# A change to a kernel

A Trainium2 kernel in raw Bass for eight cores. Each change is traced through the code before it is run; then its result is given, and at the end why.

## The inputs

From the reference program:

~~~python
kernel_name = 'mk_xattn_ffn_d2_seqx_r8_9bd6ae'
~~~

The reference program's inputs, by name, type and shape, before any split over the cores:

~~~text
x: float32 [16, 256, 128]
ctx_1024: float32 [16, 1601, 128]
mask_BxSxS2_ik1: int32 [16, 256, 1601]
mask_BxS_ik0: int32 [16, 256]
L0_xattn_Wq: float32 [16, 128, 8]
L0_xattn_bq: float32 [16, 8]
L0_xattn_Wk: float32 [16, 128, 8]
L0_xattn_bk: float32 [16, 8]
L0_xattn_Wv: float32 [16, 128, 8]
L0_xattn_bv: float32 [16, 8]
L0_xattn_Wo: float32 [128, 128]
L0_xattn_bo: float32 [128]
L0_ffn_gate_w: float32 [128, 4]
L0_ffn_gate_b: float32 [4]
L0_ffn_dp_w1: float32 [128, 64]
L0_ffn_dp_b1: float32 [64]
L0_ffn_dp_w2: float32 [64, 1]
L0_ffn_dp_b2: float32 [1]
L0_ffn_ew1: float32 [4, 128, 256]
L0_ffn_eb1: float32 [4, 256]
L0_ffn_ew2: float32 [4, 256, 128]
L0_ffn_eb2: float32 [4, 128]
L1_xattn_Wq: float32 [128, 1024]
L1_xattn_Wkv: float32 [128, 2048]
L1_xattn_Wout: float32 [1024, 128]
L1_xattn_bout: float32 [128]
L1_ffn_Wr: float32 [128, 16]
L1_ffn_Wg: float32 [16, 128, 64]
L1_ffn_Wu: float32 [16, 128, 64]
L1_ffn_Wd: float32 [16, 64, 128]
L1_ffn_Sg: float32 [128, 128]
L1_ffn_Su: float32 [128, 128]
L1_ffn_Sd: float32 [128, 128]
~~~

## The kernel

This version passes the check below. Parts that the changes do not touch are left out, as marked.

~~~python
from contextlib import ExitStack
import numpy as np
import concourse.bass as bass
from concourse import mybir
F32 = mybir.dt.float32
F16 = mybir.dt.float16
BF16 = mybir.dt.bfloat16
I32 = mybir.dt.int32
ALU = mybir.AluOpType
ACT = mybir.ActivationFunctionType
AX = mybir.AxisListType
P = 128
BANK = 512
# ... lines 14 to 28 left out
class Jobs:
# ... lines 30 to 34 left out
    def bank(self, job):
        return self.place[job] % self.banks
    def filled(self, job):
        return self.place[job] + 1
# ... lines 39 to 54 left out
def keep_warm(nc, bank, rows, columns, n):
    for _ in range(n):
        nc.tensor.matmul(bank, rows, columns, start=True, stop=True)
class Layernorm:
    def __init__(self, nc, ctx, sh, tag, split, turned=None, xn=None, x16=None):
        self.nc, self.sh, self.split, self.x16, self.whole = nc, sh, split, x16, x16 is None
# ... lines 61 to 76 left out
        self.s_out = ctx.enter_context(nc.semaphore(f"{tag}_xnT_ready"))
    def vector(self, dve):
        nc, sh = self.nc, self.sh
# ... lines 80 to 89 left out
    def vector_out(self, dve):
        nc, sh = self.nc, self.sh
# ... lines 92 to 95 left out
        if self.whole:
            dve.wait_ge(self.s_turned, 1)
            nc.vector.tensor_copy(sh.xnT[:, :], self.turned).then_inc(self.s_out, 1)
# ... lines 99 to 108 left out
    def scalar_out(self, act):
        if self.split:
            act.wait_ge(self.s_turned, 1)
            self.nc.scalar.activation(self.x16[0][:, :], self.turned, ACT.Copy).then_inc(self.s_hi, 1)
def cross_attention_0(nc, sh, a, B, SQ):
    ctx_in, mask_in = a["ctx_1024"], a["mask_BxSxS2_ik1"]
    Wq, bq, Wk, bk, Wv, bv, Wo, bo = (a["L0_xattn_" + n] for n in ("Wq", "bq", "Wk", "bk", "Wv", "bv", "Wo", "bo"))
    SK = ctx_in.shape[1]
    H, D, DK = Wq.shape
    G, HG, CP = 4, 4, 4
    KT = tiles(SK)
    NT = len(KT)
    CH = tiles(SK, BANK)
    NC = len(CH)
    U = G * NT
    UNITS = B * U
    QT = SQ // P
    TT = sh.TT
    assert HG * CP * DK == P and H == G * HG and H * DK == P and QT == 2 and B == 2
    INNER = a["L1_xattn_Wq"].shape[1]
    TB = BANK // P
    SLOTS, SCORES, LAG, PV_LAG, AHEAD = 5, 5, 2, 4, 2
    W = HG * DK
    K0_PLACED = tuple((c,) for c in range(NC))
    lead_in = [("ctxT", 0, 0), ("bias",), ("k", 0, 0), ("q", 0, 0), ("mask", 0, 0), ("ctxT", 0, 1)]
# ... lines 134 to 152 left out
    order = lead_in + [j for u in range(UNITS) for j in at[u]] + [("y", B - 1)]
    jobs = Jobs([(j, "act" if j[:2] == ("ctxT", 0) and j[2] else "dve") for j in order], 2)
# ... lines 155 to 162 left out
    with ExitStack() as ctx:
        def sb(name, shape, dt=F32):
            return ctx.enter_context(nc.sbuf_tensor("a0_" + name, shape, dt))
        def ps(name, shape, dt=F32):
            return ctx.enter_context(nc.psum_tensor("a0_" + name, shape, dt))
        def sem(name):
            return ctx.enter_context(nc.semaphore("a0_" + name))
# ... lines 170 to 205 left out
        score = [ps(f"score{i}", [P, HG // 2, SQ]) for i in range(SCORES)]
        attn_acc = ps("attn_acc", [P, 2, SQ])
        bank = [ps(f"bank{i}", [P, BANK]) for i in range(2)]
# ... lines 209 to 228 left out
        s_filled = sem("bank_filled")
        s_emptied = {"dve": sem("bank_emptied_dve"), "act": sem("bank_emptied_act")}
# ... lines 231 to 239 left out
        s_pv = sem("pv_done")
# ... lines 241 to 245 left out
        def wait_emptied(eng, job):
            who, count = jobs.emptied(job)
            eng.wait_ge(s_emptied[who], count)
# ... lines 249 to 267 left out
        late.append((sh.b_out1[:, :], all_partitions(a["L1_xattn_bout"], D)))
        late.append((mask1_i[:, :], a["mask_BxS_ik0"].rearrange("b (q p) -> p (b q)", p=P)))
        @block.sync
        def _(sp):
            WHOLE = SK // P
            def load_ctx(b):
                sp.dma_start(ctx_rows[:, 0:TB, :], ctx_in[b, 0:BANK, :].rearrange("(t p) d -> p t d", p=P)).then_inc(s_ctx_head, 16)
            def load_ctx_rest(b):
                sp.dma_start(ctx_rows[:, TB:WHOLE, :],
                             ctx_in[b, BANK:WHOLE * P, :].rearrange("(t p) d -> p t d", p=P)).then_inc(s_ctx, 16)
# ... lines 278 to 293 left out
            load_mask(0, slice(0, BANK), s_mask_head)
# ... lines 295 to 298 left out
            load_mask(0, slice(BANK, SK), s_mask)
            for n, chunks in enumerate(K0_PLACED):
# ... lines 301 to 306 left out
                if n == len(K0_PLACED) - 2:
                    sp.wait_ge(s_filled, jobs.filled(("ctxT", 0, NC - 1)))
# ... lines 309 to 314 left out
            sp.wait_ge(s_fill, NC)
            load_mask(1, slice(0, BANK), s_mask_head)
            load_mask(1, slice(BANK, SK), s_mask)
# ... lines 318 to 320 left out
            wait_emptied(sp, ("k", 1, NC - 1))
# ... lines 322 to 332 left out
        def _(pool):
# ... lines 334 to 356 left out
            def scaled_v(n):
                b, u = divmod(n, U)
                g, t = divmod(u, NT)
                r, slot = KT[t][1], n % SLOTS
                if g == 0 and t % 4 == 0:
                    wait_emptied(pool, ("v", b, t // 4))
                if n >= SLOTS:
                    pool.wait_ge(s_pv, n - SLOTS + 1)
# ... lines 365 to 401 left out
            def split_ctx(b, c):
                w = slice(CH[c][0], CH[c][0] + CH[c][1])
                return halves([x[:, w] for x in sh.ctx16[b]], ctxT[b][:, w])
            def split_w1(pair, src, k):
                w = slice(k * BANK, (k + 1) * BANK)
# ... lines 407 to 423 left out
            for b in range(B):
                for c in range(NC):
# ... lines 426 to 428 left out
            for pair, src, scale in ((sh.wk1, wkv1_in[:, 0:INNER], True), (sh.wv1, wkv1_in[:, INNER:], False),
                                     (sh.wq1, wq1_in[:, :], True)):
                if scale:
                    preparations.append(scaled(src))
                for k in range(INNER // BANK):
                    preparations += split_w1(pair, src, k)
            assert len(preparations) <= U
            pool.wait_ge(s_const, 1)
            place_q(("q", 0, 0))
            pool.wait_ge(s_zero, SLOTS)
            for n in range(UNITS):
                b, u = divmod(n, U)
                scaled_v(n)
                for job in at[n + 1] if n + 1 < UNITS else []:
# ... lines 443 to 446 left out
                if n == U:
                    pool.wait_ge(s_late, 16 * len(late))
                    wait_emptied(pool, ("ctxT", B - 1, NC - 1))
                if 0 <= n - U < len(preparations):
                    preparations[n - U]()
        @block.tensor
        def _(pe):
            def project(b, groups):
                out = bank[jobs.bank(("y", b))]
                for g in groups:
                    pe.wait_ge(s_att, b * G + g + 1)
                    for q in range(QT):
                        mm = nc.tensor.matmul(out[:, q * P:(q + 1) * P], attn[:, g, q * P:(q + 1) * P],
                                              wo_T[:, g, :], start=(q == 0 and g == 0), stop=(g == G - 1),
                                              skip_group_check=True)
                return mm
            def job(j, groups_done=0):
                if jobs.free(j):
                    who, count = jobs.free(j)
                    pe.wait_ge(s_emptied[who], count)
                bk_ = bank[jobs.bank(j)]
                if j[0] == "ctxT":
                    _, b, c = j
                    pe.wait_ge(*((s_ctx, 16 * CTX_DMAS * (b + 1)) if c else (s_ctx_head, 16 * (b + 1))))
                    for t in range(4 * c, min(4 * c + 4, NT)):
                        r = KT[t][1]
                        mm = nc.tensor.transpose(bk_[:, (t % 4) * P:(t % 4) * P + r], ctx_rows[0:r, t, :],
                                                 sh.ident[0:r, 0:r])
                elif j[0] == "mask":
                    _, b, c = j
                    turned = bk_[:, :].bitcast(BF16)
                    pe.wait_ge(s_fill, b * NC + c + 1)
                    for t in range(4 * c, min(4 * c + 4, NT)):
                        s0, r = KT[t]
                        for q in range(QT):
                            at_ = (t % 4) * SQ + q * P
                            mm = nc.tensor.transpose(turned[0:r, at_:at_ + P], fill[:, q, s0:s0 + r], sh.ident_bf[:, :])
                elif j[0] == "q":
                    _, b, g = j
                    pe.wait_ge(s_wq_rows, G)
                    pe.wait_ge(ln.s_out, 1)
                    mm = nc.tensor.matmul(bk_[:, 0:SQ], wq_rows[:, g, :, :].rearrange("d c w -> d (c w)"),
                                          sh.xnT[:, b * SQ:(b + 1) * SQ], start=True, stop=True)
                elif j[0] == "bias":
                    pe.wait_ge(s_bq, 1)
                    mm = nc.tensor.transpose(bk_[:, 0:G], bq_rows[:, :, :].rearrange("g c w -> g (c w)"), sh.ident[0:G, 0:G])
                elif j[0] == "k":
# ... lines 494 to 497 left out
                    mm = nc.tensor.matmul(bk_[:, 0:r], w_in[:, 1, :, :].rearrange("d h k -> d (h k)"),
                                          ctxT[b][:, s0:s0 + r], start=True, stop=True)
                elif j[0] == "v":
# ... lines 501 to 503 left out
                    for t in range(4 * c, min(4 * c + 4, NT)):
                        s0, r = KT[t]
                        mm = nc.tensor.matmul(bk_[0:r, (t % 4) * P:(t % 4 + 1) * P], ctxT[b][:, s0:s0 + r],
                                              w_in[:, 2, :, :].rearrange("p h k -> p (h k)"), start=True, stop=True)
                elif j[0] == "wo":
                    pe.wait_ge(s_wide, 1 + G)
                    for g in range(G):
                        mm = nc.tensor.transpose(bk_[:, g * P:(g + 1) * P],
                                                 wo_wide[:, g, :, :].rearrange("p h k -> p (h k)"), sh.ident[:, :])
                elif j[0] == "y":
                    _, b = j
                    wait_emptied(pe, ("wo",))
                    mm = project(b, range(groups_done, G))
                mm.then_inc(s_filled, 1)
            def scores(n):
                b, u = divmod(n, U)
                g, t = divmod(u, NT)
                s0, r = KT[t]
# ... lines 522 to 525 left out
                elif t == 0:
# ... lines 527 to 529 left out
                for half in range(2):
                    w = 2 * n + half
                    if w >= SCORES:
                        pe.wait_ge(s_exp, w - SCORES + 1)
                    o = score[w % SCORES][0:r, :, :]
                    nc.tensor.matmul(o, k_op[b][g][:, s0:s0 + r], q_op[b][g][:, 2 * half:2 * half + 2, :],
# ... lines 536 to 539 left out
            def pv(n):
                b, u = divmod(n, U)
                g, t = divmod(u, NT)
                r = KT[t][1]
                pe.wait_ge(s_vn, n + 1)
                if t == 0 and n:
                    pe.wait_ge(s_att, b * G + g)
                for i in range(HG):
                    mm = nc.tensor.matmul(attn_acc[32 * i:32 * i + 32, g % 2, :], vn[n % SLOTS][0:r, i, :],
                                          e[n % SLOTS][0:r, i, :], start=(t == 0), stop=(t == NT - 1))
                mm.then_inc(s_pv, 1)
            pe.wait_ge(s_id, 3)
            keep_warm(nc, attn_acc[:, 0, 0:P], sh.ident_bf[:, :], sh.ident_bf[:, :], 20)
            job(lead_in[0])
            keep_warm(nc, attn_acc[:, 0, 0:P], sh.ident_bf[:, :], sh.ident_bf[:, :], 8)
            ln.tensor(pe)
            for j in lead_in[1:]:
                job(j)
            keep_warm(nc, attn_acc[:, 0, 0:P], sh.ident_bf[:, :], sh.ident_bf[:, :], 22)
            for n in range(AHEAD):
                scores(n)
            for n in range(UNITS):
                if n >= AHEAD:
                    scores(n)
                for j in at[n]:
                    job(j)
                if n >= PV_LAG:
                    pv(n - PV_LAG)
            for n in range(UNITS - PV_LAG, UNITS):
                pv(n)
                if n == UNITS - PV_LAG:
                    who, count = jobs.free(("y", B - 1))
                    pe.wait_ge(s_emptied[who], count)
                    wait_emptied(pe, ("wo",))
                    project(B - 1, range(G - 1))
            keep_warm(nc, score[0][:, 0, 0:P], sh.ident_bf[:, :], sh.ident_bf[:, :], 10)
            job(("y", B - 1), groups_done=G - 1)
            keep_warm(nc, score[0][:, 0, 0:P], sh.ident_bf[:, :], sh.ident_bf[:, :], 16)
# ... lines 578 to 588 left out
        def _(act):
# ... lines 590 to 592 left out
            def empty(j):
                if j in hi_by["act"]:
                    act.wait_ge(s_filled, jobs.filled(j))
# ... lines 596 to 601 left out
                    nc.scalar.activation(high_part(j), bank[jobs.bank(j)][:, 0:N], ACT.Identity,
                                         bias=bias).then_inc(s_hi["act"], 1)
                elif jobs.emptied(j)[0] == "act":
                    s0, r = CH[j[2]]
                    act.wait_ge(s_filled, jobs.filled(j))
                    nc.scalar.activation(ctxT[j[1]][:, s0:s0 + r], bank[jobs.bank(j)][:, 0:r],
                                         ACT.Copy).then_inc(s_emptied["act"], 1)
            for j in lead_in:
                empty(j)
            for n in range(UNITS):
                for j in at[n - 1] if n else []:
                    empty(j)
                r = KT[n % U % NT][1]
                if n >= SLOTS:
                    act.wait_ge(s_pv, n - SLOTS + 1)
                for i in range(HG):
# ... lines 618 to 620 left out
                    ex = nc.scalar.activation(e[n % SLOTS][0:r, i, :], score[w % SCORES][0:r, i % 2, :], ACT.Exp,
                                              bias=neg_max[n % SLOTS][0:r, i:i + 1],
                                              accum_out=total[n % SLOTS][0:r, i:i + 1])
# ... lines 624 to 627 left out
        def _(dve):
# ... lines 629 to 633 left out
            def fill_chunk(b, c):
                s0, r = CH[c]
                dve.wait_ge(*((s_mask, 16 * (b + 1)) if c else (s_mask_head, 16 * (b + 1))))
                if b and c == 0:
                    dve.wait_ge(s_filled, jobs.filled(("mask", b - 1, NC - 1)))
                nc.vector.tensor_scalar(fill[:, :, s0:s0 + r], mask_i[:, :, s0:s0 + r], 0.0, MASK_FILL,
                                        ALU.is_equal, ALU.mult).then_inc(s_fill, 1)
            def empty(j):
                if jobs.emptied(j)[0] != "dve":
                    return
                bk_ = bank[jobs.bank(j)]
                dve.wait_ge(s_filled, jobs.filled(j))
                if j[0] == "ctxT":
                    s0, r = CH[j[2]]
                    ins = nc.vector.tensor_copy(ctxT[j[1]][:, s0:s0 + r], bk_[:, 0:r])
                elif j[0] == "mask":
                    _, b, c = j
                    turned = bk_[:, :].bitcast(BF16)
                    lo, hi_ = 4 * c, min(4 * c + 4, NT)
                    r = KT[hi_ - 1][1]
                    if b:
                        dve.wait_ge(s_score, 2 * ((b - 1) * U + NT * (G - 1) + hi_))
                    ins = nc.vector.tensor_copy(fillT[0:r, lo:hi_, :],
                                                turned[0:r, 0:(hi_ - lo) * SQ].rearrange("p (t q) -> p t q", q=SQ))
                elif j[0] == "v":
                    _, b, c = j
                    lo, hi_ = 4 * c, min(4 * c + 4, NT)
                    r = KT[hi_ - 1][1]
                    if b:
                        dve.wait_ge(s_vn, (b - 1) * U + NT * (G - 1) + hi_)
                    ins = nc.vector.tensor_tensor(v[0:r, lo:hi_, :], bk_[0:r, 0:(hi_ - lo) * P].rearrange("p (t d) -> p t d", d=P),
                                                  bv_all[0:r, :].unsqueeze(1).to_broadcast([r, hi_ - lo, P]), ALU.add)
                elif j[0] == "bias":
                    ins = nc.vector.tensor_copy(bq_cols[:, :], bk_[:, 0:G])
                elif j[0] in "qk":
                    bias, N = bias_of(j)
                    hi = high_part(j)
                    if j in hi_by["dve"]:
                        target_free(dve, j)
                        nc.vector.tensor_scalar(hi, bk_[:, 0:N], bias, None, ALU.add).then_inc(s_hi["dve"], 1)
                    wait_hi(dve, j)
                    def rest(dst, rows):
                        return nc.vector.scalar_tensor_tensor(out=dst, in0=bk_[rows, 0:N], scalar=bias[rows, :], in1=hi[rows, :],
# ... lines 677 to 682 left out
                elif j[0] == "wo":
                    ins = nc.vector.tensor_copy(wo_T[:, :, :], bk_[:, :].rearrange("p (g d) -> p g d", g=G))
                elif j[0] == "y":
                    ins = nc.vector.tensor_tensor(yb[:, :, :], bk_[:, 0:QT * P].rearrange("p (q d) -> p q d", q=QT),
                                                  bo_all[:, :].unsqueeze(1).to_broadcast([P, QT, P]), ALU.add)
                ins.then_inc(s_emptied["dve"], 1)
                if j[0] == "y":
                    add_to_resid(j)
            def add_to_resid(j):
                b = j[1]
                wait_emptied(dve, j)
                x = sh.resid[:, b * QT:(b + 1) * QT, :]
                nc.vector.tensor_tensor(x, x, yb[:, :, :], ALU.add).then_inc(s_y, 1)
                dve.wait_ge(s_y, b * (1 + QT) + 1)
                for q in range(b * QT, (b + 1) * QT):
                    nc.vector.bn_stats(sh.stats[:, q, :], sh.resid[:, q, :]).then_inc(s_y, 1)
            def maximum(n):
                r = KT[n % U % NT][1]
                for w in (2 * n, 2 * n + 1):
                    dve.wait_ge(s_score, w + 1)
                    nc.vector.tensor_reduce(neg_max[n % SLOTS][0:r, w % 2 * 2:w % 2 * 2 + 2],
                                            score[w % SCORES][0:r, :, :], AX.X, ALU.max,
                                            negate=True).then_inc(s_max, 1)
            def reciprocal(n):
                r, slot = KT[n % U % NT][1], n % SLOTS
                dve.wait_ge(s_exp, 2 * n + 2)
                if n >= SLOTS:
                    dve.wait_ge(s_vn, n - SLOTS + 1)
                nc.vector.reciprocal(recip[slot][0:r, :], total[slot][0:r, :]).then_inc(s_rec, 1)
            def copy_attn(bg):
                b, g = divmod(bg, G)
                dve.wait_ge(s_pv, (bg + 1) * NT)
                if b:
                    dve.wait_ge(s_filled, jobs.filled(("y", b - 1)))
# ... lines 717 to 720 left out
            empty(lead_in[0])
            ln.vector_out(dve)
            empty(lead_in[1])
            fill_chunk(0, 0)
            for j in lead_in[2:]:
# ... lines 726 to 728 left out
            for n in range(UNITS):
# ... lines 730 to 739 left out
            for n in range(UNITS - LAG, UNITS):
# ... lines 741 to 743 left out
            dve.wait_ge(s_y, B * (1 + QT))
def moe_ffn_0(nc, sh):
    TT, DH = sh.TT, sh.DH
# ... lines 747 to 749 left out
    CH = tiles(sh.ctx16[0][0].shape[1], BANK)
    NC = len(CH)
    assert HC == 2 and TT * P == BANK and TT * (DH + E) <= BANK
    HBANKS, HIDS, YBANKS, VBANKS = 3, 4, 2, 2
    with ExitStack() as ctx:
        def sb(name, shape, dt=F32):
            return ctx.enter_context(nc.sbuf_tensor("f0_" + name, shape, dt))
        def ps(name):
            return ctx.enter_context(nc.psum_tensor("f0_" + name, [P, BANK], F32))
        def sem(name):
            return ctx.enter_context(nc.semaphore("f0_" + name))
        routed = sb("routed", [P, TT, DH + E])
        dp_prod = sb("dp_prod", [P, TT, DH])
# ... lines 763 to 771 left out
        hid = [sb(f"hid{i}", [P, BANK]) for i in range(HIDS)]
        hbank = [ps(f"hbank{i}") for i in range(HBANKS)]
        ybank = [ps(f"ybank{i}") for i in range(YBANKS)]
        rbank = ps("rbank")
        vbank = [ps(f"vbank{i}") for i in range(VBANKS)]
        early = [("k", c) for c in range(NC)] + [("v", t) for t in range(V_EARLY)]
# ... lines 778 to 797 left out
        def _(pe):
            def project(m):
# ... lines 800 to 804 left out
                for i, (x, y) in enumerate(PASSES):
                    if kind == "k":
                        s0, r = CH[n]
                        mm = nc.tensor.matmul(out[:, 0:r], sh.wk1[x][:, 0:P], sh.ctx16[0][y][:, s0:s0 + r],
                                              start=(i == 0), stop=(i == 2))
                    else:
                        mm = nc.tensor.matmul(out[:, :], sh.ctx16[0][x][:, n * P:(n + 1) * P], sh.wv1[y][:, 0:BANK],
                                              start=(i == 0), stop=(i == 2))
                mm.then_inc(s_vfilled, 1)
            def hidden(n):
                e, c = divmod(n, HC)
                if n == HBANKS - 1:
                    pe.wait_ge(ln.s_out, 1)
# ... lines 818 to 825 left out
            def router():
                pe.wait_ge(ln.s_out, 1)
                for t in range(TT):
                    mm = nc.tensor.matmul(rbank[:, t * (DH + E):(t + 1) * (DH + E)], sh.xnT[:, t * P:(t + 1) * P],
                                          sh.w_router0[:, :], start=True, stop=True)
                mm.then_inc(s_router, 1)
            def out(e):
# ... lines 833 to 835 left out
                nc.tensor.matmul(y[:, :], sh.ones[:, :], sh.b2_rows[:, e, :].unsqueeze(1).to_broadcast([3, TT, D]),
                                 start=True, stop=False, skip_group_check=True)
                for c in range(HC):
                    n = e * HC + c
                    pe.wait_ge(s_hid, n + 1)
                    for t in range(TT):
                        mm = nc.tensor.matmul(y[:, t * D:(t + 1) * D], hid[n % HIDS][:, t * P:(t + 1) * P],
                                              sh.w_e2[:, e, c, :], start=False, stop=(c == HC - 1),
                                              skip_group_check=True)
                mm.then_inc(s_y, 1)
            project(0)
            project(1)
            ln.tensor(pe)
            project(2)
# ... lines 850 to 853 left out
            project(3)
            project(4)
            for e in range(E):
# ... lines 857 to 859 left out
                for m in range(5 + 2 * e, min(7 + 2 * e, len(early))):
                    project(m)
# ... lines 862 to 864 left out
        def _(act):
            def copy_early(m):
                kind, n = early[m]
                act.wait_ge(s_vfilled, m + 1)
                if kind == "k":
                    s0, r = CH[n]
                    nc.scalar.activation(sh.k[0][0][:, s0:s0 + r], vbank[m % VBANKS][:, 0:r], ACT.Copy,
                                         scale=1.0 / W_SCALE).then_inc(s_khi, 1)
                else:
                    nc.scalar.activation(sh.v[:, n, 0:BANK], vbank[m % VBANKS][:, :], ACT.Copy).then_inc(s_v, 1)
# ... lines 875 to 906 left out
        def _(dve):
# ... lines 908 to 919 left out
            tt(routed[:, :, :], rbank[:, 0:TT * (DH + E)].rearrange("p (t r) -> p t r", t=TT),
               sh.b_router0[:, :].unsqueeze(1).to_broadcast([P, TT, DH + E]), ALU.add).then_inc(s_route, 1)
            dve.wait_ge(s_route, c.up())
            stt(out=dp_prod[:, :, :], in0=routed[:, :, 0:DH], scalar=0.0,
                in1=sh.w_dp2[:, :].unsqueeze(1).to_broadcast([P, TT, DH]), op0=ALU.max, op1=ALU.mult).then_inc(s_route, 1)
# ... lines 925 to 931 left out
            logits = routed[:, :, DH:]
# ... lines 933 to 991 left out
                nc.vector.bn_stats(sh.stats[:, t, :], sh.resid[:, t, :]).then_inc(s_stats, 1)
            dve.wait_ge(s_stats, TT)
def cross_attention_1(nc, sh, a, B, SQ):
    D, INNER = sh.wq1[0].shape
    TT = sh.TT
    DH = sh.DIM_HEAD
    HP = INNER // P
    SK = sh.ctx16[0][0].shape[1]
    KT = tiles(SK)
    NT = len(KT)
    CH = tiles(SK, BANK)
    NC = len(CH)
    QT = SQ // P
# ... lines 1005 to 1011 stand in the diff
    extra = {s: [] for s in range(STEPS)}
    v_left = [("v", 0, 0, t) for t in range(V_EARLY + 3, NT)]
    for n, j in enumerate(v_left):
        extra[n // 2].append(j)
    PER = U // 2
    for n, (b, half) in enumerate(((0, 1), (1, 0), (1, 1))):
        for t in range(NT):
            extra[2 + PER * n + PER * t // NT].append(("v", b, half, t))
    for n in range(1, PAIRS1):
        b, p = divmod(n, HP)
        extra[max(0, QT * n - 3)].append(("q", b, p))
        for c in range(NC):
            extra[0 if n == 1 else QT * n - 3 + c // 2].append(("k", b, p, c))
# ... lines 1025 to 1031 stand in the diff
            return pv + [("project", HP - 1, HP)]
        end = [("project", 0, HP - 1)] if s == UNITS else []
# ... lines 1034 to 1044 stand in the diff
        def sb(name, shape, dt=F32):
            return ctx.enter_context(nc.sbuf_tensor("a1_" + name, shape, dt))
        def ps(name, shape, dt=F32):
            return ctx.enter_context(nc.psum_tensor("a1_" + name, shape, dt))
        def sem(name):
            return ctx.enter_context(nc.semaphore("a1_" + name))
        qT = [sb(f"qT{i}", [P, QPAIRS, SQ], F16) for i in range(2)]
        kT, v = sh.k, sh.v
        k_in = [sb(f"k_in{i}", [P, BANK]) for i in range(2)]
        e = [sb(f"e{i}", [P, SK]) for i in range(SLOTS)]
        least2 = [sb(f"least2_{i}", [P, 2]) for i in range(SLOTS)]
        least = [sb(f"least{i}", [P, 1]) for i in range(SLOTS)]
        total = [sb(f"total{i}", [P, 1]) for i in range(SLOTS)]
        recip = [sb(f"recip{i}", [P, 1]) for i in range(SLOTS)]
        eT = [[sb(f"eT{k}_{i}", [P, NT, P]) for i in range(2)] for k in range(2)]
        outT = sb("outT", [P, HP, SQ])
        yb = sb("yb", [P, QT, D])
        F, PAIRS = sh.F, sh.PAIRS
        gu_pieces = [(i, k, min(TB, PAIRS + 1 - k)) for i in range(2) for k in range(0, PAIRS + 1, TB)]
        w_gu_in = [x[:, 0:2 * BANK].bitcast(F32).rearrange("d (n f) -> d n f", f=P) for x in sh.ctx_space[0]]
# ... lines 1065 to 1071 stand in the diff
        s_filled = sem("bank_filled")
        s_emptied = {who: sem("bank_emptied_by_" + who) for who in ("act", "dve")}
        s_khi = sem("k_hi_ready")
        s_k = sem("k_parts_ready")
        s_qhi = sem("q_hi_ready")
        s_score = sem("score_halves_ready")
        s_sub = sem("score_halves_taken")
        s_least = sem("least_ready")
# ... lines 1080 to 1087 stand in the diff
        s_gu_in = [sem(f"gate_and_up_pieces_in_{i}") for i in range(2)]
        s_split = sem("gate_and_up_pieces_split")
        s_prep = sem("second_expert_weights_prepared")
        block = ctx.enter_context(nc.Block())
        def unit(d):
            b, r = divmod(d, U)
            return b, r // QT, r % QT
        def taken(i, half):
            return score[:, 2 * BANK * i:2 * BANK * i + (SK - 2 * BANK if half else 2 * BANK)]
        def wait_emptied(eng, job):
            who, count = jobs.emptied(job)
            eng.wait_ge(s_emptied[who], count)
        late = [(sh.w_router1[:, :], a["L1_ffn_Wr"])]
        late.append((sh.w_d[:, 0:PAIRS, :], a["L1_ffn_Wd"].rearrange("(n i) f d -> (i f) n d", i=2)))
        late.append((sh.w_d[:, PAIRS, :], a["L1_ffn_Sd"]))
        @block.sync
        def _(sp):
            with nc.allow_non_contiguous_dma(reason="narrow weights, once"):
                for dst, src in late:
                    sp.dma_start(dst, src).then_inc(s_late, 16)
                sp.wait_ge(s_filled, CTX_USED)
                for m, (i, k, n) in enumerate(gu_pieces):
                    if m >= 2:
                        sp.wait_ge(s_split, m - 1)
                    src = a["L1_ffn_" + ("Sg", "Su")[i]]
                    if k < PAIRS:
                        src = a["L1_ffn_" + ("Wg", "Wu")[i]][2 * k:2 * (k + n)].rearrange("e d f -> d e f")
                        sp.dma_start(w_gu_in[m % 2].rearrange("d n (i f) -> d (n i) f", f=F), src).then_inc(s_gu_in[m % 2], 16)
                    else:
                        sp.dma_start(w_gu_in[m % 2][:, 0, :], src).then_inc(s_gu_in[m % 2], 16)
            sp.wait_ge(s_late, 16 * len(late))
        @block.tensor
        def _(pe):
# ... lines 1121 to 1127 stand in the diff
                return mm
            def job(j):
                if jobs.free(j):
                    who, count = jobs.free(j)
                    pe.wait_ge(s_emptied[who], count)
                bk_ = bank[jobs.bank(j)]
                if j[0] == "q":
                    _, b, p = j
                    for n, (x, y) in enumerate(PASSES):
                        mm = nc.tensor.matmul(bk_[:, 0:SQ], sh.wq1[x][:, p * P:(p + 1) * P],
                                              x16[y][:, b * SQ:(b + 1) * SQ], start=(n == 0), stop=(n == 2))
                elif j[0] == "k":
                    _, b, p, c = j
                    s0, r = CH[c]
                    for n, (x, y) in enumerate(PASSES):
                        mm = nc.tensor.matmul(bk_[:, 0:r], sh.wk1[x][:, p * P:(p + 1) * P],
                                              sh.ctx16[b][y][:, s0:s0 + r], start=(n == 0), stop=(n == 2))
                elif j[0] == "v":
                    _, b, half, t = j
                    s0, r = KT[t]
                    w = slice(half * BANK, (half + 1) * BANK)
                    for i, (x, y) in enumerate(PASSES):
                        mm = nc.tensor.matmul(bk_[0:r, :], sh.ctx16[b][x][:, s0:s0 + r], sh.wv1[y][:, w],
                                              start=(i == 0), stop=(i == 2))
                elif j[0] == "t":
                    _, d, i, c = j
                    pe.wait_ge(s_norm, 2 * d + i + 1)
                    for t in range(4 * c, min(4 * c + 4, NT)):
# ... lines 1156 to 1161 stand in the diff
            def scores(d, half):
                b, p, q = unit(d)
                n = b * HP + p
                if half == q == 0:
                    wait_emptied(pe, ("q", b, p))
                if q == 0 and n:
                    pe.wait_ge(s_k, k_jobs.index(("k", b, p, 2 * half + 1)) + 1)
                if d or half:
                    pe.wait_ge(s_sub, 4 * d + 2 * half)
                for s0, r in CH[2 * half:2 * half + 2]:
                    for m, (x, y) in enumerate(PASSES):
                        for i in range(2):
                            rows = slice(DH * i, DH * (i + 1))
                            at = s0 - 2 * BANK * half
# ... lines 1176 to 1197 stand in the diff
                mm = project(B - 1, range(lo, hi), score)
                if hi == HP:
                    mm.then_inc(s_last, 1)
# ... lines 1201 to 1216 stand in the diff
            r = KT[hi - 1][1]
            return (eT[d % 2][i][0:r, lo:hi, :],
                    bank[jobs.bank(j)][0:r, 0:(hi - lo) * P].rearrange("p (t q) -> p t q", q=P))
        @block.scalar
        def _(act):
            ln.scalar(act)
            ln.scalar_out(act)
            def q_high(j):
                _, b, p = j
                n = b * HP + p
                act.wait_ge(s_filled, jobs.filled(j))
                if n >= QPAIRS:
                    act.wait_ge(s_score, 2 * QT * (n - QPAIRS + 1))
                nc.scalar.activation(qT[0][:, n % QPAIRS, :], bank[jobs.bank(j)][:, 0:SQ], ACT.Copy,
                                     scale=-1.0 / W_SCALE).then_inc(s_qhi, 1)
            def copy_k(j):
                m, r = k_jobs.index(j), CH[j[3]][1]
                act.wait_ge(s_filled, jobs.filled(j))
                if m >= 2:
                    act.wait_ge(s_k, m - 1)
                nc.scalar.activation(k_in[m % 2][:, 0:r], bank[jobs.bank(j)][:, 0:r], ACT.Copy,
                                     scale=1.0 / W_SCALE).then_inc(s_emptied["act"], 1)
# ... lines 1239 to 1245 stand in the diff
                u = 2 * d + i
                act.wait_ge(s_least, u + 1)
                x = e[u % SLOTS][:, :]
                nc.scalar.activation(x, x, ACT.Exp, bias=least[u % SLOTS][:, 0:1], scale=-SCORE_SCALE,
# ... lines 1250 to 1265 stand in the diff
                    elif j[0] == "k":
                        copy_k(j)
                    elif j[0] == "t" and emptier(j) == "act":
                        copy_turned(j)
# ... lines 1270 to 1276 stand in the diff
            done = Steps()
            def split_k(j):
                _, b, p, c = j
                m, n = k_jobs.index(j), b * HP + p
                s0, r = CH[c]
                wait_emptied(pool, j)
                if n >= K_RING:
                    pool.wait_ge(s_score, 2 * QT * (n - K_RING + 1))
                src = k_in[m % 2][:, 0:r]
                hi, lo = (x[:, s0:s0 + r] for x in kT[n % K_RING])
                nc.gpsimd.tensor_scalar(hi, src, 1.0, 1.0, ALU.mult, ALU.mult).then_inc(s_khi, 1)
                pool.wait_ge(s_khi, m + 1)
                nc.gpsimd.tensor_tensor(lo, src, hi, ALU.subtract).then_inc(s_k, 1)
# ... lines 1290 to 1307 left out
            def order_rows():
                E = sh.order.shape[1]
                for x in range(E):
                    nc.gpsimd.memset(sh.order[:, x:x + 1], float(E - x)).then_inc(s_prep, 1)
                    done.up()
            preparations = [select_rows(j) for j in range(TT)] + [order_rows]
            PREPARED_FROM = U
            preparations += [split_gu(m) for m in range(len(gu_pieces))]
            assert PREPARED_FROM + len(preparations) <= UNITS
            nc.gpsimd.tensor_scalar(sh.ident16[:, :], sh.ident[:, :], 1.0, 1.0, ALU.mult, ALU.mult).then_inc(s_prep, 1)
            done.up()
            for s in range(UNITS + 1):
                for u in (2 * s - 2, 2 * s - 1) if s else ():
                    pool.wait_ge(s_rec, u + 1)
                    x = e[u % SLOTS][:, :]
                    nc.gpsimd.tensor_scalar(x, x, recip[u % SLOTS][:, 0:1], 1.0, ALU.mult, ALU.mult).then_inc(s_norm, 1)
                for j in steps[s]:
# ... lines 1325 to 1328 left out
        @block.vector
        def _(dve):
            def empty(j):
                dve.wait_ge(s_filled, jobs.filled(j))
                bk_ = bank[jobs.bank(j)]
                if j[0] == "y":
                    add_to_resid(j[1], bk_)
                elif j[0] == "q":
                    n = j[1] * HP + j[2]
                    dve.wait_ge(s_qhi, n + 1)
                    hi, lo = (x[:, n % QPAIRS, :] for x in qT)
                    nc.vector.scalar_tensor_tensor(out=lo, in0=bk_[:, 0:SQ], scalar=-1.0 / W_SCALE, in1=hi,
                                                   op0=ALU.mult, op1=ALU.subtract).then_inc(s_emptied["dve"], 1)
# ... lines 1342 to 1353 stand in the diff
                nc.vector.tensor_tensor(yb[:, :, :], projected[:, 0:QT * D].rearrange("p (q d) -> p q d", q=QT),
                                        sh.b_out1[:, :].unsqueeze(1).to_broadcast([P, QT, D]),
                                        ALU.add).then_inc(s_emptied["dve"], 1)
                by_dve = [j for j in order if emptier(j) == "dve"]
                dve.wait_ge(s_emptied["dve"], jobs.emptied(("y", b))[1] if b < B - 1 else len(by_dve) + 1)
                x = sh.resid[:, b * QT:(b + 1) * QT, :]
                nc.vector.tensor_tensor(x, x, yb[:, :, :], ALU.add).then_inc(s_y, 1)
                dve.wait_ge(s_y, b * (1 + QT) + 1)
                for q in range(b * QT, (b + 1) * QT):
                    nc.vector.bn_stats(sh.stats[:, q, :], sh.resid[:, q, :]).then_inc(s_y, 1)
            def take(d, i, half):
                b, _, q = unit(d)
                u = 2 * d + i
                if i == 0:
                    dve.wait_ge(s_score, 2 * d + half + 1)
                if half == 0 and d >= 2:
                    dve.wait_ge(s_filled, jobs.filled(("t", d - 2, i, NC - 1)))
                w = slice(0, 2 * BANK) if half == 0 else slice(2 * BANK, SK)
                nc.vector.tensor_scalar(e[u % SLOTS][:, w], taken(i, half), sh.mask_fill[:, b * QT + q:b * QT + q + 1], None,
                                        ALU.add, ALU.min, accum_out=least2[u % SLOTS][:, half:half + 1]).then_inc(s_sub, 1)
            def least_of(d, i):
                dve.wait_ge(s_sub, 4 * d + 3 + i)
                u = 2 * d + i
                x = least2[u % SLOTS]
                nc.vector.tensor_scalar(least[u % SLOTS][:, :], x[:, 0:1], x[:, 1:2], SCORE_SCALE,
                                        ALU.min, ALU.mult).then_inc(s_least, 1)
            def reciprocal(u):
                dve.wait_ge(s_exp, u + 1)
                nc.vector.reciprocal(recip[u % SLOTS][:, :], total[u % SLOTS][:, :]).then_inc(s_rec, 1)
            ln.vector(dve)
            ln.vector_out(dve)
            for j in lead_in:
                if emptier(j) == "dve":
                    empty(j)
            for s, todo in enumerate(steps):
                for j in todo:
                    if j[0] == "scores":
                        for i in range(2):
                            take(s, i, j[2])
                            if j[2]:
                                least_of(s, i)
# ... lines 1395 to 1401 stand in the diff
            dve.wait_ge(s_y, B * (1 + QT))
def moe_ffn_1(nc, sh, out):
    TT, E, F = sh.TT, sh.order.shape[1], sh.F
    D = sh.w_gu[0].shape[0]
    N = sh.PAIRS + 1
    RING, TOP = 2, 2
    LAST = 2
    AHEAD = 3
    WIDE, HIDS = 4, 3
    assert 2 * F == P and TT * 2 * E == P and TT * P == BANK
    with ExitStack() as ctx:
        def sb(name, shape, dt=F32):
            return ctx.enter_context(nc.sbuf_tensor("f1_" + name, shape, dt))
        def ps(name):
            return ctx.enter_context(nc.psum_tensor("f1_" + name, [P, BANK], F32))
        def sem(name):
            return ctx.enter_context(nc.semaphore("f1_" + name))
# ... lines 1419 to 1426 left out
        silu = [sb(f"silu{i}", [P, BANK]) for i in range(RING)]
        gated = [sb(f"gated{i}", [P, BANK]) for i in range(WIDE)]
        hid = [[sb(f"hid{i}_{k}", [P, BANK], F16) for k in range(2)] for i in range(HIDS)]
        w_d = [sb(f"w_d{k}", [P, N, D], F16) for k in range(2)]
        total = sb("total", [P, TT, D])
        gbank = [ps(f"gbank{i}") for i in range(RING)]
        ubank = [ps(f"ubank{i}") for i in range(RING)]
        cbank = [ps(f"cbank{i}") for i in range(RING)]
        ybank = ps("ybank")
# ... lines 1436 to 1475 left out
        def _(pe):
# ... lines 1477 to 1487 left out
            def router():
                pe.wait_ge(ln.s_out, 1)
# ... lines 1490 to 1508 left out
            def down(n):
                if n == 0:
                    pe.wait_ge(s_wd, 2)
                for i, (x, w) in enumerate(((0, 0), (0, 1), (1, 0))):
                    if i != 1:
                        pe.wait_ge(*((s_lo, n + 1) if x else (s_hi, n + 1)))
                    for t in range(TT):
                        mm = nc.tensor.matmul(ybank[:, t * D:(t + 1) * D], hid[n % HIDS][x][:, t * P:(t + 1) * P],
                                              w_d[w][:, slot(n), :], start=(n == t == i == 0),
                                              stop=(n == N - 1 and i == 2), skip_group_check=True)
                mm.then_inc(s_down, 1)
            keep_warm(nc, ybank[:, :], sh.w_gu[0][:, 0, 0, :], sh.w_gu[0][:, 0, 0:BANK // P, :], 6)
            ln.tensor(pe)
            keep_warm(nc, ybank[:, :], sh.w_gu[0][:, 0, 0, :], sh.w_gu[0][:, 0, 0:BANK // P, :], 4)
# ... lines 1523 to 1538 left out
        def _(act):
# ... lines 1540 to 1548 left out
            def high(n):
# ... lines 1550 to 1552 left out
                nc.scalar.activation(hid[n % HIDS][0][:, :], gated[n % WIDE][:, :], ACT.Copy).then_inc(s_hi, 1)
# ... lines 1554 to 1563 left out
        def _(dve):
# ... lines 1565 to 1590 left out
            lower_first = sh.order[:, :].unsqueeze(1).to_broadcast([P, TT, E])
# ... lines 1592 to 1638 left out
def program(nc, a, out):
    B, SQ, D = a["x"].shape
    SK = a["ctx_1024"].shape[1]
    TT = B * SQ // P
    E0, _, HE = a["L0_ffn_ew1"].shape
    DH = a["L0_ffn_dp_w1"].shape[1]
    INNER = a["L1_xattn_Wq"].shape[1]
    E1, _, F = a["L1_ffn_Wg"].shape
    with ExitStack() as ctx:
        def sb(name, shape, dt=F32):
            return ctx.enter_context(nc.sbuf_tensor(name, shape, dt))
        sh = Shared()
        sh.TT, sh.DH, sh.F, sh.PAIRS, sh.DIM_HEAD = TT, DH, F, E1 * F // P, 64
        sh.resid = sb("resid", [P, TT, D])
        sh.xnT = sb("xnT", [D, B * SQ])
        sh.stats = sb("stats", [P, TT, 6])
        sh.ident = sb("ident", [P, P])
        sh.unused, sh.tables_brought = sb("unused", [P, 16]), 0
        sh.ident_bf = sb("ident_bf", [P, P], BF16)
        sh.ctx_space = [[sb(f"ctx16_{b}_{i}", [D, SK + SK % 2], F16) for i in range(2)] for b in range(B)]
        sh.ctx16 = [[x[:, 0:SK] for x in pair] for pair in sh.ctx_space]
        sh.wq1, sh.wk1, sh.wv1 = ([sb(f"{x}_{i}", [D, INNER], F16) for i in range(2)] for x in ("wq1", "wk1", "wv1"))
        sh.w_out1 = sb("w_out1", [P, INNER // P, D])
        sh.b_out1 = sb("b_out1", [P, D])
        sh.mask_fill = sb("mask_fill", [P, TT])
        with ExitStack() as first:
            def sb0(name, shape, dt=F32):
                return first.enter_context(nc.sbuf_tensor(name, shape, dt))
# ... lines 1667 to 1671 left out
            sh.w_router0 = sb0("w_router0", [D, DH + E0])
            sh.b_router0 = sb0("b_router0", [P, DH + E0])
            sh.w_dp2 = sb0("w_dp2", [P, DH])
# ... lines 1675 to 1684 left out
        sh.w_gu = [sb(f"w_gu{i}", [D, 2, sh.PAIRS + 1, P], F16) for i in range(2)]
        sh.w_d = sb("w_d", [P, sh.PAIRS + 1, D])
        sh.w_router1 = sb("w_router1", [D, E1])
        sh.select = sb("select", [P, TT, E1, F], F16)
        sh.order = sb("order", [P, E1])
        sh.ident16 = sb("ident16", [P, P], F16)
# ... lines 1691 to 1710 left out
~~~

## The check

Each version is built for the chip and then run in the instruction-level simulator with its race detector on. The run must end, and the outputs must be finite and agree with the reference within bounds. A version can fail by a data race, a semaphore race, a deadlock, NaN or inf, wrong values, a read of memory that it has not written, or a refusal by the build. The simulator fills memory that was never written with NaN and refuses most reads of bytes that still belong to an earlier tile.

## Change 1, to the kernel above

~~~diff
--- before.py
+++ after.py
@@ -1005,7 +1005,7 @@
     U = HP * QT
     UNITS = B * U
     PAIRS1 = B * HP
-    SLOTS, BANKS, QPAIRS = 4, 3, 4
+    SLOTS, BANKS, QPAIRS = 4, 4, 4
     TB = BANK // P
     assert 2 * DH == P and B == 2 and QT == 2 and INNER == 2 * BANK and NC == 4 and HP == 8 and K_RING == 4
     STEPS = UNITS + 2
@@ -1025,7 +1025,7 @@
     extra[U + 2].append(("y", 0))
     def step(s):
         first, second = ([("t", s - 1, i, c) for c in range(NC)] if 1 <= s <= UNITS else [] for i in range(2))
-        pv = [("pv", s - 2, t) for t in range(NT)] if s >= 2 else []
+        pv = [("pv", s - 2)] if s >= 2 else []
         half = [[("scores", s, k)] if s < UNITS else [] for k in range(2)]
         v, k, other = ([j for j in extra[s] if j[0] in kind] for kind in ("v", "k", "qy"))
         if s == UNITS + 1:
@@ -1034,11 +1034,11 @@
         return [*half[0], *pv, *v, *k, *other, *half[1], *first, *second, *end]
     steps = [step(s) for s in range(STEPS)]
     lead_in = [("v", 0, 0, V_EARLY), ("v", 0, 0, V_EARLY + 1), ("q", 0, 0), ("v", 0, 0, V_EARLY + 2)]
-    order = lead_in + [j for todo in steps for j in todo if j[0] in ("t", "v", "k", "q", "y")]
+    order = lead_in + [j for todo in steps for j in todo if j[0] in ("t", "v", "k", "q", "pv", "y")]
     def emptier(j):
         if j[0] == "t":
-            return "dve" if j[2:] in ((0, 2), (1, 1), (1, 3)) else "act"
-        return "act" if j[0] == "k" else "dve"
+            return "dve" if j[2:] in ((0, 3), (1, 0), (1, 2)) else "act"
+        return "act" if j[0] in ("k", "pv") else "dve"
     jobs = Jobs([(j, emptier(j)) for j in order], BANKS)
     q_jobs, k_jobs = ([j for j in order if j[0] == kind] for kind in "qk")
     with ExitStack() as ctx:
@@ -1065,7 +1065,6 @@
         CTX_USED = max(jobs.filled(("v", 0, 1, NT - 1)), jobs.filled(("k", 0, HP - 1, NC - 1)))
         score = ps("score", [P, NC * BANK])
         bank = [ps(f"bank{i}", [P, BANK]) for i in range(BANKS)]
-        out_acc = ps("out_acc", [P, BANK])
         x16 = [sh.xnT[:, :].bitcast(F16)[:, i * B * SQ:(i + 1) * B * SQ] for i in range(2)]
         ln = Layernorm(nc, ctx, sh, "ln2", split=True, x16=x16, turned=score[:, 0:BANK],
                        xn=outT[:, 0:TT * P // SQ, :].rearrange("p h q -> p (h q)").rearrange("p (t d) -> p t d", t=TT))
@@ -1080,8 +1079,6 @@
         s_exp = sem("exp_done")
         s_rec = sem("recip_ready")
         s_norm = sem("weights_normalised")
-        s_pv = sem("pv_done")
-        s_out = sem("outT_ready")
         s_last = sem("last_projection_filled")
         s_y = sem("resid_steps")
         s_late = sem("second_expert_weights_in")
@@ -1121,7 +1118,7 @@
             def project(b, pairs, out):
                 for p in pairs:
                     for q in range(QT):
-                        pe.wait_ge(s_out, U * b + QT * p + q + 1)
+                        wait_emptied(pe, ("pv", U * b + QT * p + q))
                         mm = nc.tensor.matmul(out[:, q * P:(q + 1) * P], outT[:, p, q * P:(q + 1) * P],
                                               sh.w_out1[:, p, :], start=(p == 0 and q == 0), stop=(p == HP - 1),
                                               skip_group_check=True)
@@ -1156,6 +1153,19 @@
                         s0, r = KT[t]
                         mm = nc.tensor.transpose(bk_[0:r, (t % 4) * P:(t % 4 + 1) * P],
                                                  e[(2 * d + i) % SLOTS][:, s0:s0 + r], sh.ident[:, :])
+                elif j[0] == "pv":
+                    _, d = j
+                    b, p, q = unit(d)
+                    wait_emptied(pe, ("t", d, 1, NC - 2))
+                    wait_emptied(pe, ("t", d, 1, NC - 1))
+                    wait_emptied(pe, ("v", b, p // (HP // 2), NT - 1))
+                    for t in range(NT):
+                        r = KT[t][1]
+                        for i in range(2):
+                            h = 2 * p + i
+                            mm = nc.tensor.matmul(bk_[DH * i:DH * (i + 1), 0:P], v[0:r, t, h * DH:(h + 1) * DH],
+                                                  eT[d % 2][i][0:r, t, :], start=(t == 0), stop=(t == NT - 1),
+                                                  skip_group_check=True)
                 elif j[0] == "y":
                     mm = project(j[1], range(HP), bk_)
                 mm.then_inc(s_filled, 1)
@@ -1176,22 +1186,6 @@
                             mm = nc.tensor.matmul(taken(i, half)[:, at:at + r], qT[x][rows, n % QPAIRS, q * P:(q + 1) * P],
                                                   kT[n % K_RING][y][rows, s0:s0 + r], start=(m == 0), stop=(m == 2))
                 mm.then_inc(s_score, 1)
-            def pv(d, t):
-                b, p, q = unit(d)
-                if t == 0:
-                    if d:
-                        pe.wait_ge(s_out, d)
-                    wait_emptied(pe, ("t", d, 1, NC - 2))
-                    wait_emptied(pe, ("t", d, 1, NC - 1))
-                    wait_emptied(pe, ("v", b, p // (HP // 2), NT - 1))
-                r = KT[t][1]
-                for i in range(2):
-                    h = 2 * p + i
-                    mm = nc.tensor.matmul(out_acc[DH * i:DH * (i + 1), 0:P], v[0:r, t, h * DH:(h + 1) * DH],
-                                          eT[d % 2][i][0:r, t, :], start=(t == 0), stop=(t == NT - 1),
-                                          skip_group_check=True)
-                if t == NT - 1:
-                    mm.then_inc(s_pv, 1)
             def project_last(lo, hi):
                 if lo == 0:
                     pe.wait_ge(s_sub, 4 * UNITS)
@@ -1201,16 +1195,16 @@
             for j in lead_in[:2]:
                 job(j)
             ln.tensor(pe)
-            keep_warm(nc, out_acc[:, :], sh.wv1[0][:, 0:P], sh.ctx16[0][0][:, 0:BANK], 6)
+            keep_warm(nc, score[:, 2 * BANK:3 * BANK], sh.wv1[0][:, 0:P], sh.ctx16[0][0][:, 0:BANK], 6)
             pe.wait_ge(ln.s_lo, 1)
             for j in lead_in[2:]:
                 job(j)
             for todo in steps:
                 for j in todo:
-                    if j[0] in ("t", "v", "k", "q", "y"):
+                    if j[0] in ("scores", "project"):
+                        {"scores": scores, "project": project_last}[j[0]](*j[1:])
+                    else:
                         job(j)
-                    else:
-                        {"scores": scores, "pv": pv, "project": project_last}[j[0]](*j[1:])
         def turned(j):
             _, d, i, c = j
             lo, hi = 4 * c, min(4 * c + 4, NT)
@@ -1239,7 +1233,7 @@
             def copy_turned(j):
                 act.wait_ge(s_filled, jobs.filled(j))
                 if j[1] >= 2:
-                    act.wait_ge(s_pv, j[1] - 1)
+                    act.wait_ge(s_filled, jobs.filled(("pv", j[1] - 2)))
                 dst, src = turned(j)
                 nc.scalar.activation(dst, src, ACT.Copy).then_inc(s_emptied["act"], 1)
             def exp(d, i):
@@ -1250,16 +1244,17 @@
                                      accum_out=total[u % SLOTS][:, 0:1]).then_inc(s_exp, 1)
             def copy_out(d):
                 b, p, q = unit(d)
-                act.wait_ge(s_pv, d + 1)
+                act.wait_ge(s_filled, jobs.filled(("pv", d)))
                 if b:
                     act.wait_ge(s_filled, jobs.filled(("y", b - 1)))
-                nc.scalar.activation(outT[:, p, q * P:(q + 1) * P], out_acc[:, 0:P], ACT.Copy).then_inc(s_out, 1)
+                nc.scalar.activation(outT[:, p, q * P:(q + 1) * P], bank[jobs.bank(("pv", d))][:, 0:P],
+                                     ACT.Copy).then_inc(s_emptied["act"], 1)
             for j in lead_in:
                 if j[0] == "q":
                     q_high(j)
             for s, todo in enumerate(steps):
                 for j in todo:
-                    if j[0] == "pv" and j[2] == NT - 1 and s <= UNITS:
+                    if j[0] == "pv":
                         copy_out(j[1])
                     elif j[0] == "q":
                         q_high(j)
@@ -1270,7 +1265,6 @@
                 if s < UNITS:
                     exp(s, 0)
                     exp(s, 1)
-            copy_out(UNITS - 1)
             bring_table(nc, sh, ACT.Sqrt)
         @block.gpsimd
         def _(pool):
@@ -1342,12 +1336,12 @@
                 elif j[0] == "v":
                     _, b, half, t = j
                     if b:
-                        dve.wait_ge(s_pv, U // 2 * (half + 1))
+                        dve.wait_ge(s_filled, jobs.filled(("pv", U // 2 * (half + 1) - 1)))
                     r = KT[t][1]
                     nc.vector.tensor_copy(v[0:r, t, half * BANK:(half + 1) * BANK], bk_[0:r, :]).then_inc(s_emptied["dve"], 1)
                 else:
                     if j[1] >= 2:
-                        dve.wait_ge(s_pv, j[1] - 1)
+                        dve.wait_ge(s_filled, jobs.filled(("pv", j[1] - 2)))
                     dst, src = turned(j)
                     nc.vector.tensor_copy(dst, src).then_inc(s_emptied["dve"], 1)
             def add_to_resid(b, projected):
@@ -1395,7 +1389,7 @@
                     if j == todo[0] and 1 <= s <= UNITS:
                         reciprocal(2 * s - 2)
                         reciprocal(2 * s - 1)
-                    if j[0] in "tvqy" and emptier(j) == "dve":
+                    if j[0] in ("t", "v", "q", "y") and emptier(j) == "dve":
                         empty(j)
             dve.wait_ge(s_last, 1)
             add_to_resid(B - 1, score)
~~~

### Trace

1. The diff, hunk by hunk.
 a. `BANKS` goes from 3 to 4.
 b. The per-tile `("pv", s - 2, t)` entries become a single `("pv", s - 2)`.
 c. `order` gains "pv". `emptier` moves the DVE's turned jobs to (0,3), (1,0), (1,2) and gives "pv" to act.
 d. PSUM tensor `out_acc` goes away.
 e. Semaphores `s_pv` and `s_out` go away.
 f. `project` waits on `wait_emptied(pe, ("pv", ...))`.
 g. `job` gains a "pv" branch writing `bk_`; function `pv` with its `s_out` wait goes away.
 h. `keep_warm` writes `score[:, 2 * BANK:3 * BANK]`; the PE dispatch is rewritten.
 i. `copy_turned` and the DVE's "v" and "t" waits move from `s_pv` to `s_filled`.
 j. `copy_out` waits on `s_filled`, reads the rotating bank and increments `s_emptied["act"]`; it runs at every "pv" entry, and the trailing call goes.
 k. The DVE's string test becomes a tuple test.

2. Space in PSUM. `score` is [P, 4·512] fp32, which is 4 banks, and `bank` is now 4 banks: 8 × 2 KiB, all of PSUM. Before it was 4 + 3 + 1. The sum is unchanged.

3. Constants for hand runs. The assert gives HP = 8, QT = 2, B = 2, NC = 4, so U = 16, UNITS = 32, PAIRS1 = 16, STEPS = 34, PER = 8. Four chunks of 512 put NT between 13 and 16.

4. New emptiers against the PV operand waits. The PE waits for `("t", d, 1, NC - 2)` = (1,2), now DVE, and `("t", d, 1, NC - 1)` = (1,3), now act. DVE's set ends at (1,2); act's (0,0), (0,1), (0,2), (1,1), (1,3) ends at (1,3). Each engine empties in list order and counts on its own semaphore, so these two waits cover all eight copies into `eT`.

5. Does act empty in the order that `Jobs` counts? In a step the list is scores, pv, v, k, other, scores, t, t. Act walks the same `todo`: `copy_out`, `copy_k`, `copy_turned`. The counts match.

6. Accumulation in a shared bank. The two heads write partitions 0–63 and 64–127, so their `start` flags clear different quadrants; the Trainium skill's PSUM page puts the zero region at bank × quadrants written. All NT tiles run without another job between them, and each head's first matmul has `start` set (`t == 0`), so leftover bits do no harm.

7. `keep_warm` on score bank 2. `turned` of the layernorm is score bank 0. The next writers of bank 2 are later PE matmuls, in PE order, and those scores start with `start=(m == 0)`. Nothing else touches bank 2 in between on the printed lines.

8. Early trips of the rotation. At s = 2, pv(0) follows t(0,1,0..3); four places back is t(0,1,0), emptied by DVE in step 1. Act's `copy_out(0)` has b = 0, so it waits only for pv(0) filled, then empties. The next jobs of the step can go round the four banks. Steps 2 to 17 all have d ≤ 15, b = 0, the same picture.

9. Last trips. Step 32 holds pv(30), t(31) and project 0..6, which needs pv up to 16 + 13 = 29, emptied at step 31. Step 33 holds pv(31), then project 7, which needs pv(30) and pv(31). Act reaches `copy_out(31)` inside the loop at step 33, so dropping the trailing call loses nothing.

10. Middle trip, the batch change. `copy_out` still contains `if b: act.wait_ge(s_filled, jobs.filled(("y", b - 1)))`, ahead of the activation that now also frees a rotating bank. First d with b = 1 is 16, handled in step 18. Question: does anything between pv(16) and y(0) need pv(16)'s bank?

11. Contents of step 18. `extra[U + 2].append(("y", 0))` puts y(0) in step 18. The v loop, n = 2, fills `extra[2 + 16 + 8 * t // NT]`: t = 0 and 1 give 18, since 8 < NT and 16 ≥ NT for every NT from 13 to 16. So two v jobs. The k loop puts c = 2, 3 of pair n at 2n − 2; n = 10 gives 18: k(1,2,2) and k(1,2,3). For n ≥ 2 q goes to odd steps 2n − 3, so none here. The `return` line makes the list:
 scores(18,0), pv(16), v(1,1,0), v(1,1,1), k(1,2,2), k(1,2,3), y(0), scores(18,1), t(17,…).

12. Places. Let pv(16) be at place x. The v jobs are x+1, x+2; k jobs x+3, x+4; y(0) is x+5. `bank(job)` is `place % banks` with banks = 4, so k(1,2,3) at x+4 lands in pv(16)'s bank. On the PE, `job` begins with `if jobs.free(j)` and `pe.wait_ge(s_emptied[who], count)`. The body of `free` is left out, but the bank's previous holder is pv(16), whose emptier is act.

13. Follow both engines. Act, step 18: waits for pv(16) filled (x+1), met; then for `jobs.filled(("y", 0))` = x+6. The PE has filled pv, v, v and k(1,2,2), so `s_filled` stands at x+4. It next waits for act's count for pv(16), which only `copy_out(16)` raises. Act needs x+6, reached only after k(1,2,3) and y(0). Neither can move: a cycle.

14. Could another engine break it? `s_emptied["act"]` is raised only by act on the printed lines, and act is in order, so later act jobs cannot supply the count. y(0) cannot overtake k(1,2,3) on the PE.

15. Check against the earlier version, which passes. There pv sat in `out_acc` outside the rotation. With 3 banks, v, v, k, k, y at places p..p+4 needed only earlier jobs from step 17 and the two v jobs, which DVE empties. Act could hold at y(0) while k(1,2,2) and k(1,2,3) stood full. The count therefore agrees with a passing parent, and the cycle comes from putting pv in the rotation.

16. DVE's moved waits: v(1,1,·) waits for pv 15 filled, place in step 17, met. The t copies wait on pv(d−2) filled, a step earlier. No trouble there.

17. Weighing. PSUM fits, operands are legal, the data waits carry over. The one fault is the cycle in step 18, fixed by static order and independent of timing: PE at k(1,2,3) waits for pv(16) emptied, act at `copy_out(16)` waits for y(0) filled. The forecast is a deadlock in the second cross-attention.

Verdict before the run: it deadlocks (chance of passing: 3 in 100).

### Result

The version deadlocked.

~~~text
DeadlockException: Deadlock detected!
simulate(): machine quiescent with 20 timeline(s) still parked — deadlock:
  core 0 I-4222: parked on SemWait { wait: SyncWait { sync_type: semaphore, id: 195, ant_name: Some("a1_gate_and_up_pieces_split"), wait_mode: sem_ge_imm, wait_value: Some(1), wait_reg: None }, receive_overhead_ns: 0 }
  core 0 I-6311: parked on SemWait { wait: SyncWait { sync_type: semaphore, id: 179, ant_name: Some("a1_bank_emptied_by_act"), wait_mode: sem_ge_imm, wait_value: Some(140), wait_reg: None }, receive_overhead_ns: 29 }
  core 0 I-8473: parked on SemWait { wait: SyncWait { sync_type: semaphore, id: 178, ant_name: Some("a1_bank_filled"), wait_mode: sem_ge_imm, wait_value: Some(239), wait_reg: None }, receive_overhead_ns: 8 }
  core 0 I-9138: parked on SemWait { wait: SyncWait { sync_type: semaphore, id: 179, ant_name: Some("a1_bank_emptied_by_act"), wait_mode: sem_ge_imm, wait_value: Some(141), wait_reg: None }, receive_overhead_ns: 8 }
  core 0 I-9915: parked on SemWait { wait: SyncWait { sync_type: semaphore, id: 178, ant_name: Some("a1_bank_filled"), wait_mode: sem_ge_imm, wait_value: Some(239), wait_reg: None }, receive_overhead_ns: 7 }
[cut]
~~~

## Trying a fix

Step 13 found it: in the cut message one timeline waits for emptied-by-act 140, `pv(16)`'s release, and act for bank_filled 239, `y(0)`. A repair must put `y(0)` ahead of `pv(16)`; placing it in step 17 keeps the `outT` guard and the rotation.

~~~diff
--- before.py
+++ after.py
@@ -1023,5 +1023,5 @@
         for c in range(NC):
             extra[0 if n == 1 else QT * n - 3 + c // 2].append(("k", b, p, c))
-    extra[U + 2].append(("y", 0))
+    extra[U + 1].append(("y", 0))
     def step(s):
         first, second = ([("t", s - 1, i, c) for c in range(NC)] if 1 <= s <= UNITS else [] for i in range(2))
~~~

Step 17 now runs pv(15), the last v(1,0), two k jobs, q(1,2), then y(0). Its projection needs only pv(0) to pv(15), and `copy_out(15)` has no y wait, so act frees that bank. `copy_out(16)` then waits on an earlier job. All counts derive from `order`. The risk is a hidden cycle or race in step 17; the q and k waits there reach only older scores, so a pass is likely. Chance of passing: 90 in 100.

The patched version passed the check.

The pass confirms the reordering: the cycle is gone and no second fault shows in the simulator (the patched version was not run on a chip). The patch cures the fault. It gives up a step of slack between `copy_out(15)` and `y(0)`. "A repair must put `y(0)` ahead of `pv(16)`" is too strong: in step 18, `y(0)` anywhere between `pv(16)` and `k(1,2,2)` would also break the cycle. Just after `k(1,2,2)` it would not: there `y(0)` would itself be the next job in `pv(16)`'s bank.

## Why change 1 failed

The rule: an engine's wait ahead of the copy that frees a bank may not name the next job in that bank, or a job that PE issues after it. Here this follows from PE's program order and the rotation by `place % banks`. In the parent, pv used `out_acc`, outside the rotation, so act's hold at y(0) kept from PE only `out_acc` and the banks of k(1,2,2) and k(1,2,3), none of which PE needed again before y(0). The code's own waits form the cycle, so a chip would hang as well (not run).

The trace in hindsight. The forecast was right, by the real cause. Steps 10 to 13 decided it, and they hold. Step 12 rested on the left-out body of `free`; the message's 140 supports it, since by count that is act's total once pv(16) is emptied. The printed 239 is step 13's x+6, with x = 233. Step 14's "on the printed lines" doubt also closes: no left-out line raised act's count to 140. Step 8's "can go round the four banks" was not run out place by place, but the stop in step 18 shows that the earlier steps went through, and the patched version's pass covers the later ones. Step 7's layernorm lines stay partly unseen; the pass showed no fault there.

To carry over. When an accumulator moves into a rotating set of PSUM banks, check every wait ahead of the copy that frees its bank, in the engine that empties it: none may need the next job in that bank, or a job that the filling engine issues after it.
